# A change to a kernel

A Trainium2 kernel in raw Bass. Each change is traced through the code before it is run; then its result is given, and at the end why.

## The inputs

From the reference program:

~~~python
kernel_name = 'mk_adaln_ffn_d2_seqx_r4_fc2c5a'
~~~

The reference program's inputs, by name, type and shape:

~~~text
x: float32 [128, 64, 256]
cond_1024: float32 [128, 256]
L0_cond_W: float32 [256, 512]
L0_cond_b: float32 [256]
L0_cond_alpha: float32 [256]
L0_ffn_clip_x: float32 [1]
L0_ffn_clip_down: float32 [1]
L0_ffn_w_gate: float32 [704, 256]
L0_ffn_w_up: float32 [704, 256]
L0_ffn_w_down: float32 [256, 704]
L1_cond_w_q: float32 [256, 256]
L1_cond_b_q: float32 [256]
L1_cond_w_k: float32 [256, 256]
L1_cond_b_k: float32 [256]
L1_cond_w_v: float32 [256, 256]
L1_cond_b_v: float32 [256]
L1_cond_w_o: float32 [256, 256]
L1_cond_b_o: float32 [256]
L1_cond_w_f1: float32 [256, 1024]
L1_cond_b_f1: float32 [1024]
L1_cond_w_f2: float32 [1024, 256]
L1_cond_b_f2: float32 [256]
L1_cond_w_ada: float32 [256, 1536]
L1_cond_b_ada: float32 [1536]
L1_ffn_weight: float32 [256, 256]
L1_ffn_bias: float32 [256]
~~~

## The kernel

This version passes the check below. Parts that the changes do not touch are left out, as marked.

~~~python
import math
from contextlib import ExitStack
import numpy as np
import concourse.bass as bass
from concourse import mybir
F32 = mybir.dt.float32
BF16 = mybir.dt.bfloat16
I32 = mybir.dt.int32
I8 = mybir.dt.int8
F8 = mybir.dt.float8e4
ALU = mybir.AluOpType
ACT = mybir.ActivationFunctionType
AX = mybir.AxisListType
P = 128
B, T, D = 128, 64, 256
C = D // P
ROWS = B * T
INNER = 704
IC = -(-INNER // P)
FF = 1024
FC = FF // P
HEADS, HD = 16, 16
PAIRS = HEADS // 2
NG = 16
GR = ROWS // NG
GT = GR // P
GB = GR // T
BLK = 32
NBLK = D // BLK
EPAIRS = GB // 2
# ... lines 31 to 34 left out
MAX_TANH = float(np.float32(1.0 - 1e-5))
CLIP = math.atanh(MAX_TANH)
# ... lines 37 to 48 left out
class Chain:
    def __init__(self, eng, sem, base=0):
        self.eng, self.sem, self.base, self.n = eng, sem, base, 0
    def add(self, ins):
        ins.then_inc(self.sem, 1)
        self.n += 1
    def wait(self, back=0):
        self.eng.wait_ge(self.sem, self.base + (self.n - back))
    def do(self, ins):
        self.add(ins)
        self.wait()
# ... lines 60 to 74 left out
def recurrence(nc, dr, k):
# ... lines 76 to 80 left out
    with ctx:
# ... lines 82 to 155 left out
        def _(sp):
# ... lines 157 to 181 left out
            for n in range(T // H):
                half = n % 2
# ... lines 184 to 203 left out
                        last = nc.tensor.transpose(gsum[0][half][:, at:at + P], w0[:, oc, ic * P:(ic + 1) * P], k["ident"][:, :])
# ... lines 205 to 207 left out
                last = nc.tensor.transpose(gsum[1][0][:, cc * P:(cc + 1) * P], cond[:, cc * P:(cc + 1) * P], k["ident"][:, :])
# ... lines 209 to 223 left out
            def transpose(t):
                if t % H == 0:
                    pe.wait_ge(x_loaded[(t % U) // H], (t // U + 1) * 16)
                if t >= 2:
                    pe.wait_ge(xt_ready, t - 1)
                for c in range(C):
                    last = nc.tensor.transpose(xps[t % 2][:, c * P:(c + 1) * P], xrow[:, t % U, c * P:(c + 1) * P], k["ident"][:, :])
                last.then_inc(x_turned, 1)
# ... lines 232 to 253 left out
                        last = nc.tensor.transpose(turned[0][:, cc * D + rc * P:cc * D + (rc + 1) * P], wmq[:, rc, cc * P:(cc + 1) * P], k["ident"][:, :])
# ... lines 255 to 417 left out
                nc.vector.tensor_reduce(out=k["mask"][:, a:a + 1], in_=k["ident"][:, :].rearrange("p (g a d) -> p g a d", a=2, d=HD)[:, :, a, :],
                                        axis=AX.XY, op=ALU.add).then_inc(fold_step, 1)
# ... lines 420 to 474 left out
def hidden(nc, dr, k):
    ctx = ExitStack()
    with ctx:
# ... lines 478 to 572 left out
            nc.tensor.transpose(pg[0][:, 0:P], wide[:, :], k["ident"][:, :]).then_inc(turned, 1)
# ... lines 574 to 598 left out
            nc.tensor.transpose(pg[0][:, 0:P], wide[:, :], k["ident"][:, :]).then_inc(turned, 1)
        @block.scalar
        def _(act):
# ... lines 602 to 611 left out
            for g in range(NG):
                for j in range(IC):
# ... lines 614 to 618 left out
                    if j in BY_POOL:
                        if g >= 1:
                            act.wait_ge(pool_hid, (g - 1) * len(BY_POOL) + BY_POOL.index(j) + 1)
                        nc.scalar.activation(up[:, BY_POOL.index(j), :], pu[n % NB][:, :], ACT.Copy,
                                             scale=k["wxscale"][:, IC + j:IC + j + 1]).then_inc(up_ready, 1)
# ... lines 624 to 683 left out
def ffn(nc, dr, k):
    ctx = ExitStack()
    with ctx:
# ... lines 687 to 784 left out
        def _(pe):
# ... lines 786 to 789 left out
                    last = nc.tensor.transpose(pmt[:, D + rc * P:D + (rc + 1) * P], f1[:, f % 2, rc, :], k["ident"][:, :])
# ... lines 791 to 798 left out
            for n in range(NG):
                for half in range(2):
# ... lines 801 to 803 left out
                    for r in range(2):
                        rows = slice((2 * half + r) * P, (2 * half + r + 1) * P)
# ... lines 806 to 824 left out
                    last = nc.tensor.matmul(pmt[h * T:(h + 1) * T, v * T:(v + 1) * T], mvt[:, :, v], k["ident"][:, :].rearrange("p (m h) -> p h m", h=2)[:, h, :],
                                            start=True, stop=True)
# ... lines 827 to 857 left out
        def _(pool):
# ... lines 859 to 865 left out
            def add_x(n, half):
# ... lines 867 to 869 left out
                rows = xout[:, n % 3, 2 * half:2 * half + 2, :]
# ... lines 871 to 879 left out
        def _(dve):
# ... lines 881 to 909 left out
            for n in range(NG + 3):
                if n >= 3 and n % 2 and (n - 3) // 2 < FC:
                    add_bias((n - 3) // 2)
                if n == 4:
                    dve.wait_ge(b1_loaded, 16)
                    nc.vector.tensor_tensor_reduce(out=junkb[:, :], in0=b1c[:, :], in1=b1c[:, :], scale=1.0, scalar=0.0, op0=ALU.mult, op1=ALU.add,
                                                   accum_out=bsq[:, :]).then_inc(bsq_ready, 1)
# ... lines 917 to 937 left out
class NormScales:
# ... lines 939 to 993 left out
    def vector_norm(self, dve):
        nc, k, t = self.nc, self.k, self.v
        mean, scale, shift = k["mv"][:, self.cols, 0], k["ln"][:, self.cols, 0], k["ln"][:, self.cols, 1]
# ... lines 997 to 1030 left out
        self.first, self.parts, self.ones, self.eps2 = tiles["first"], tiles["parts"], tiles["ones"], tiles["eps2"]
        self.bmax, self.brec, self.junk, self.sc = tiles["bmax"], tiles["brec"], tiles["junk"], tiles["sc"]
        self.fT, self.fW, self.fM = tiles["fT"], tiles["fW"], tiles["fM"]
        self.S = {n: t[:, :] for n, t in self.sc.items()}
    def x1_row(self, g, j):
        return self.k["x1"][:, g * GT + j, :]
MLP_SMALL = ("un2", "lu", "ru", "su", "quad", "q2", "lq", "rq", "s1", "yn2", "ly", "ry", "sy", "sy2", "an2", "am2", "xa",
# ... lines 1038 to 1044 left out
class MlpOnPool:
# ... lines 1046 to 1048 left out
        pool, S, s = self.pool, self.z.S, self.s
# ... lines 1050 to 1054 left out
        pool, S, s = self.pool, self.z.S, self.s
# ... lines 1056 to 1058 left out
        pool.tensor_scalar(S["sy"], S["ry"], CLIP, 1.0, ALU.mult, ALU.min).then_inc(s["sy_ready"], 1)
    def scaled_norms(self, g):
        pool, S, s = self.pool, self.z.S, self.s
# ... lines 1062 to 1069 left out
        pool, S, s, sq = self.pool, self.z.S, self.s, self.k["sq"]
# ... lines 1071 to 1080 left out
    def gate_step(self, g):
        pool, S, s, sq = self.pool, self.z.S, self.s, self.k["sq"]
        ps = Small(self.nc, Chain(pool, s["pool_gate"], 8 * g))
        pool.wait_ge(s["pool_pre"], 4 * (g + 1))
        if g >= 1:
            pool.wait_ge(s["pool_top"], g)
            pool.wait_ge(s["mob_ready"], g)
        pool.wait_ge(s["act_tail"], 8 * g + 6)
        ps.tt(S["th"], S["om"], S["inv"], ALU.mult)
        ps.tt(S["den"], sq[:, g * GT:(g + 1) * GT, 0], S["th"], ALU.mult)
        ps.tt(S["den"], S["den"], S["xs"], ALU.add)
        ps.tt(S["den"], S["den"], S["th"], ALU.mult)
        ps.c.wait()
        pool.tensor_scalar(S["den"], S["den"], 1.0, EPS, ALU.add, ALU.max).then_inc(s["den_ready"], 1)
        ps.c.add(pool.tensor_tensor(S["top"], S["xs"], S["th"], ALU.add))
        ps.c.add(pool.tensor_tensor(S["k"], S["w"], S["th"], ALU.mult))
        ps.tt(S["top"], S["top"], S["th"], ALU.mult)
        ps.ts(S["top"], S["top"], 1.0, 1.0, ALU.mult, ALU.add)
        assert ps.c.n == 8
    def factors(self, g):
        pool, S, s = self.pool, self.z.S, self.s
# ... lines 1102 to 1107 left out
        pool.tensor_tensor(S["A"], S["top"], S["iden"], ALU.mult).then_inc(s["pool_top"], 1)
# ... lines 1109 to 1119 left out
        pool.tensor_tensor(self.blocks(z.q0), self.blocks(z.x2), self.spread(z.brec), ALU.mult, saturate=False).then_inc(s["v_ready"], 1)
# ... lines 1121 to 1142 left out
                last = nc.tensor.transpose(z.fT[:, c * GR + j * P:c * GR + (j + 1) * P], z.u[g % 2][:, j, c * P:(c + 1) * P], k["ident"][:, :])
# ... lines 1144 to 1169 left out
                last = nc.tensor.transpose(z.fM[:, c * GR + j * P:c * GR + (j + 1) * P], z.xd[:, j, c * P:(c + 1) * P], k["ident"][:, :])
# ... lines 1171 to 1180 left out
class MlpOnScalar:
# ... lines 1182 to 1184 left out
        nc, act, z, s, S = self.nc, self.act, self.z, self.s, self.z.S
# ... lines 1186 to 1197 left out
        nc, act, s, S = self.nc, self.act, self.s, self.z.S
# ... lines 1199 to 1204 left out
    def norms_y(self, g):
        nc, act, z, s, S = self.nc, self.act, self.z, self.s, self.z.S
        if g == 0 and self.t:
            act.wait_ge(self.t["pv_ready"], NG * EPAIRS)
        for j in range(GT):
# ... lines 1210 to 1212 left out
            nc.scalar.activation(z.junk[2], z.y2[:, j, :], ACT.Square, accum_out=z.sc["yn2"][:, j:j + 1]).then_inc(s["yn_ready"], 1)
        act.wait_ge(s["yn_ready"], (g + 1) * GT)
        if g >= 1:
            act.wait_ge(s["sy_ready"], g)
# ... lines 1217 to 1219 left out
    def norms_a(self, g):
        nc, act, z, s = self.nc, self.act, self.z, self.s
        act.wait_ge(s["a_ready"], g + 1)
        for j in range(GT):
# ... lines 1224 to 1227 left out
            nc.scalar.activation(z.junk[1], z.a[g % 2][:, j, :], ACT.Square, accum_out=z.sc["an2"][:, j:j + 1]).then_inc(s["an_ready"], 1)
    def tanh_parts(self, g):
        nc, act, z, s, S = self.nc, self.act, self.z, self.s, self.z.S
# ... lines 1231 to 1241 left out
    def inverse(self, g):
        nc, act, s, S = self.nc, self.act, self.s, self.z.S
        act.wait_ge(s["den_ready"], g + 1)
        if g >= 1:
            act.wait_ge(s["mob_ready"], g)
# ... lines 1247 to 1250 left out
    def scaled_u(self, g):
        nc, act, z, s = self.nc, self.act, self.z, self.s
        act.wait_ge(s["su_ready"], g + 1)
        for j in range(GT):
            nc.scalar.activation(z.u[g % 2][:, j, :], z.u[g % 2][:, j, :], ACT.Copy, scale=z.sc["su"][:, j:j + 1]).then_inc(s["us_ready"], 1)
    def turned_u(self, g):
        nc, act, z, s = self.nc, self.act, self.z, self.s
        act.wait_ge(s["utp_ready"], g + 1)
        if g >= 1:
            act.wait_ge(s["w_ready"], g * GT)
        elif self.t:
            act.wait_ge(self.t["qkv_ready"], NG * GT)
        for c in range(C):
            nc.scalar.activation(z.ut[:, c, :], z.fT[:, c * GR:(c + 1) * GR], ACT.Copy).then_inc(s["ut_ready"], 1)
    def scaled_a(self, g):
        nc, act, z, s = self.nc, self.act, self.z, self.s
        act.wait_ge(s["mob_ready"], g + 1)
        act.wait_ge(s["xa_ready"], (g + 1) * GT)
        for j in range(GT):
            nc.scalar.activation(z.a[g % 2][:, j, :], z.a[g % 2][:, j, :], ACT.Copy, scale=z.sc["B"][:, j:j + 1]).then_inc(s["ab_ready"], 1)
    def turned_xd(self, g):
# ... lines 1272 to 1275 left out
        elif self.t:
            act.wait_ge(self.t["score_ready"], NG * EPAIRS)
        for c in range(C):
            nc.scalar.activation(z.xdt[:, c, :], z.fM[:, c * GR:(c + 1) * GR], ACT.Copy).then_inc(s["xdt_ready"], 1)
class MlpOnVector:
# ... lines 1281 to 1298 left out
    def modulate(self, g):
        nc, dve, z, s = self.nc, self.dve, self.z, self.s
        u = z.u[g % 2]
        dve.wait_ge(s["xh_ready"], (g + 1) * GT)
        dve.wait_ge(s["sc_loaded"], (g + 1) * 32)
        nc.vector.tensor_tensor(u, u, z.scb[:, :, :], ALU.mult).then_inc(s["um_ready"], 1)
    def quads(self, g):
        nc, dve, k, z, s, S = self.nc, self.dve, self.k, self.z, self.s, self.z.S
        for j in range(GT):
# ... lines 1308 to 1312 left out
            nc.vector.tensor_tensor_reduce(out=z.junk[4], in0=z.fW[:, j, D:2 * D], in1=z.u[g % 2][:, j, :], scale=1.0, scalar=0.0,
                                           op0=ALU.mult, op1=ALU.add, accum_out=z.sc["quad"][:, j:j + 1]).then_inc(s["quad_ready"], 1)
# ... lines 1315 to 1318 left out
    def outer(self, g):
        nc, dve, k, z, s, S = self.nc, self.dve, self.k, self.z, self.s, self.z.S
        dve.wait_ge(s["act_q"], 2 * (g + 1))
        if g >= 1:
            dve.wait_ge(s["y2_ready"], g * GT)
        nc.vector.tensor_scalar(S["s1"], S["rq"], CLIP, 1.0, ALU.mult, ALU.min).then_inc(s["s1_ready"], 1)
        dve.wait_ge(s["s1_ready"], g + 1)
        if g >= 1:
# ... lines 1327 to 1333 stand in the diff
            nc.vector.scalar_tensor_tensor(z.y2[:, j, :], z.fW[:, j, 0:D], z.sc["s1"][:, j:j + 1], k["b2"][:, :], ALU.mult, ALU.add).then_inc(s["y2_ready"], 1)
    def gated(self, g):
        nc, dve, z, s = self.nc, self.dve, self.z, self.s
        dve.wait_ge(s["y2_ready"], (g + 1) * GT)
        dve.wait_ge(s["gb_loaded"], (g + 1) * 32)
# ... lines 1339 to 1341 left out
    def gate_sums(self, g):
        nc, dve, z, s = self.nc, self.dve, self.z, self.s
        dve.wait_ge(s["a_ready"], g + 1)
        for j in range(GT):
# ... lines 1346 to 1349 left out
            nc.vector.tensor_tensor_reduce(out=z.junk[3], in0=z.a[g % 2][:, j, :], in1=z.x1_row(g, j), scale=2.0, scalar=0.0,
                                           op0=ALU.mult, op1=ALU.add, accum_out=z.sc["xa"][:, j:j + 1]).then_inc(s["xa_ready"], 1)
    def moved(self, g):
        nc, dve, z, s = self.nc, self.dve, self.z, self.s
        if g >= 1:
            dve.wait_ge(s["v_ready"], g)
        elif self.t:
            dve.wait_ge(self.t["qbd_loaded"], NG * 64)
        dve.wait_ge(s["pool_top"], g + 1)
        for j in range(GT):
            dve.wait_ge(s["ab_ready"], g * GT + j + 1)
            nc.vector.scalar_tensor_tensor(z.x2[:, j, :], z.x1_row(g, j), z.sc["A"][:, j:j + 1], z.a[g % 2][:, j, :], ALU.mult, ALU.add).then_inc(s["x2_ready"], 1)
# ... lines 1362 to 1374 left out
    def result(self, g):
        nc, dve, z, s = self.nc, self.dve, self.z, self.s
        for h in range(2):
            dve.wait_ge(s["mx_ready"], 2 * g + h + 1)
            if h == 0:
# ... lines 1380 to 1382 left out
                elif self.t:
                    dve.wait_ge(self.t["score_ready"], NG * EPAIRS)
# ... lines 1385 to 1408 left out
def attention_mlp(nc, dr, k, out):
    ctx = ExitStack()
    with ctx:
# ... lines 1412 to 1422 left out
        qk = m.sb("qk", [P, GT, 2 * D])
        qt = m.sb("qt", [P, C, GR])
        qbd = m.sb("qbd", [P, C, 4, GR])
        kpar = m.sb("kpar", [P, C, GB, 2, T])
# ... lines 1427 to 1430 left out
        ot = m.sb("ot", [P, C, GB, T])
        yo = m.sb("yo", [P, GT, D])
        a = m.sb("a", [P, GT, D])
        gb = m.sb("gb", [P, GT, D])
        xb = m.sb("xb", [P, GT, D])
        junk1 = m.sb("junk1", [P, D], BF16)
        junk2 = m.sb("junk2", [P, D], BF16)
# ... lines 1438 to 1440 left out
        NH = GT * 3 * HEADS
# ... lines 1442 to 1444 left out
        fac = m.sb("fac", [P, 3 * GT, HEADS])
        eps2 = m.sb("eps2", [P, 1])
        sc = {n: m.sb("s_" + n, [P, GT]) for n in ("un2", "lu", "ru", "su", "yn2", "ly", "ry", "sy", "sy2", "an2", "am2", "xa", "la", "rn", "n", "e", "l1", "inv", "ld", "iden",
                                                    "num", "den", "th", "k", "A", "B")}
        S = {n: t[:, :] for n, t in sc.items()}
        fA = m.ps("fA", [P, 1024])
        fB = m.ps("fB", [P, 1024])
        bank = m.ps("bk", [P, GT, 512])
# ... lines 1453 to 1460 stand in the diff
        for tag in ("_x", "_a", "_b"):
            s.update({n + tag: m.sem(n + tag) for n in NORM_SIGNALS})
        N = ROWS // P
        def rows4(flat, at):
            return flat[:, at:at + GT * D].rearrange("p (j d) -> p j d", d=D)
        flat_o = o[:, :, :].rearrange("p e d -> p (e d)")
        rden = o[:, :, :].rearrange("p (n e) d -> p n (e d)", e=2)
        flat_ot = ot[:, :, :, :].rearrange("p c e t -> p (c e t)")
# ... lines 1469 to 1471 left out
        flat_qk = qk[:, :, :].rearrange("p j w -> p (j w)")
# ... lines 1473 to 1477 left out
        flat_kpar = kpar[:, :, :, :, :].rearrange("p c e a t -> p (c e a t)")
        flat_vbd = vbd[:, :, :, :, :].rearrange("p j h q w -> p (j h q w)")
        z = MlpTiles(k, u=(u[:, :, :], xf[:, :, :]), a=(rows4(flat_y, GT * D), rows4(flat_y, 2 * GT * D)), scb=scb[:, :, :], shb=shb[:, :, :],
# ... lines 1481 to 1486 left out
                     sc={n: m.sb("z_" + n, [P, GT]) for n in MLP_SMALL}, fT=fA, fW=bank, fM=fB)
# ... lines 1488 to 1494 left out
        def once(stage, g):
            if 0 <= g < NG and (stage.__func__, g) not in issued:
                issued.add((stage.__func__, g))
                stage(g)
# ... lines 1499 to 1506 left out
        def by_batch(x):
            return x.rearrange("p (b t) -> p b t", t=T)
        @block.sync
        def _(sp):
# ... lines 1511 to 1543 left out
            for i in range(NG + 1):
                head, front, mid, tail = stages(i)
# ... lines 1546 to 1552 left out
                if i == NG:
                    sp.wait_ge(s["hs_ready"], NG * GT)
# ... lines 1555 to 1559 left out
                if front:
                    sp.wait_ge(s["qts_ready"], (i + 1) * C)
# ... lines 1562 to 1566 left out
                if mid:
                    if i >= 2:
                        sp.wait_ge(s["x1_ready"], (i - 1) * GT)
                    sp.dma_start(xb[:, :, :], row_group(k["x_dram"], i - 1)).then_inc(s["xb_loaded"], 16)
            sp.wait_ge(s["score_ready"], NG * EPAIRS)
# ... lines 1572 to 1583 left out
        def _(pool):
            clear(pool, k["spent"])
            start = Chain(pool, s["pool_start"])
            for t, v in ((eps2[:, :], EPS * EPS), (ones[:, :], 1.0)):
# ... lines 1588 to 1593 left out
            pool.memset(sc["e"][:, 0:1], 0.0).then_inc(s["const_ready"], 1)
# ... lines 1595 to 1602 left out
                pool.wait_ge(s["um_ready"], g + 1)
                pool.wait_ge(s["sh_loaded"], (g + 1) * 32)
                pool.tensor_tensor(u[:, :, :], u[:, :, :], shb[:, :, :], ALU.add).then_inc(s["u_ready"], 1)
            def clip_u(g):
                pool.wait_ge(s["act_u"], 2 * (g + 1))
# ... lines 1608 to 1613 stand in the diff
                ps.tt(S["sy2"], S["sy"], S["sy"], ALU.mult)
                pool.wait_ge(s["an_ready"], (g + 1) * GT)
                if g >= 1:
                    pool.wait_ge(s["act_tail"], 8 * g - 2)
                ps.tt(S["am2"], S["sy2"], S["an2"], ALU.mult, s["am_ready"])
            def gate_step(i):
                g = i - 2
                ps = Small(nc, Chain(pool, s["pool_tail"], g * 13 + 1))
                pool.wait_ge(s["act_tail"], 8 * g + 6)
                pool.wait_ge(s["xa_ready"], (g + 1) * GT)
                ps.ts(S["num"], S["e"], -1.0, 1.0, ALU.mult, ALU.add)
                ps.tt(S["th"], S["num"], S["inv"], ALU.mult)
                ps.tt(S["k"], S["th"], S["rn"], ALU.mult)
                ps.tt(S["th"], S["th"], S["th"], ALU.mult)
                ps.tt(S["k"], S["k"], S["sy"], ALU.mult)
                ps.tt(S["num"], S["k"], S["xa"], ALU.mult)
                ps.ts(S["num"], S["num"], 2.0, 1.0, ALU.mult, ALU.add)
                ps.tt(S["den"], k["sq"][:, g * GT:(g + 1) * GT, 0], S["th"], ALU.mult)
                ps.tt(S["den"], S["den"], S["num"], ALU.add)
                ps.c.wait()
                pool.tensor_scalar(S["den"], S["den"], EPS, 0.0, ALU.max, ALU.add).then_inc(s["den_ready"], 1)
                ps.tt(S["num"], S["num"], S["th"], ALU.add)
                ps.tt(S["k"], S["k"], k["sq"][:, g * GT:(g + 1) * GT, 1], ALU.mult)
                ps.c.wait()
                pool.wait_ge(s["act_tail"], 8 * g + 8)
                ps.tt(S["A"], S["num"], S["iden"], ALU.mult)
                ps.tt(S["B"], S["k"], S["iden"], ALU.mult, s["mob_ready"])
                assert ps.c.n == 12
# ... lines 1642 to 1644 left out
            start.do(pool.memset(headsum[0:T, 0:HD], 1.0))
            pool.memset(headsum[T:2 * T, HD:2 * HD], 1.0).then_inc(s["zero_ready"], 1)
            pool.wait_ge(s["zero_ready"], 1)
            clip_u(0)
            for i in range(NG + 1):
                head, front, mid, tail = stages(i)
# ... lines 1651 to 1682 stand in the diff
                once(second.scaled_norms, i - 2)
                once(second.products, i - 4)
                once(second.clip_u, i)
                once(second.prepared, i - 2)
                once(second.gate_step, i - 2)
                once(second.quotients, i - 3)
                once(second.factors, i - 2)
                if i == 1:
                    scaled_norms(NG - 1)
                    gate_step(NG + 1)
                once(second.clip_y, i - 1)
        @block.tensor
        def _(pe):
            second = MlpOnTensor(nc, pe, k, z, zs, s)
            def turn_x(g):
                pe.wait_ge(s["u_ready"], g + 1)
                if g >= 1:
                    pe.wait_ge(s["y_ready"], g * GT - 1)
                for c in range(C):
                    for j in range(GT):
                        last = nc.tensor.transpose(fA[:, c * GR + j * P:c * GR + (j + 1) * P], u[:, j, c * P:(c + 1) * P], k["ident"][:, :])
                last.then_inc(s["xt_ready"], 1)
            def turn(i):
                head, front, mid, tail = stages(i)
# ... lines 1707 to 1713 stand in the diff
                        for c in range(C):
                            for r in range(2):
                                rows, at = slice(r * T, (r + 1) * T), (e % 2 * C + c) * 2 * T
                                last = nc.tensor.matmul(bk[r][:, at:at + 2 * T], kpar[rows, c, e, :, :].rearrange("p a t -> p (a t)"),
                                                        qbd[rows, c, 2 * r:2 * r + 2, e * T:(e + 1) * T], start=True, stop=True)
                    last.then_inc(s["score_ready"], 1)
                def values(n):
                    if n == 0:
                        pe.wait_ge(s["vbd_ready"], i * 4)
                    if n >= 2:
                        pe.wait_ge(s["o_ready"], (i - 1) * EPAIRS + n - 1)
                    pe.wait_ge(s["exp_ready"], (i - 1) * EPAIRS + n + 1)
                    for h in range(2):
                        for c in range(C):
                            for q in range(4):
                                x = h * C + c
                                nc.tensor.matmul(bk[2 + n % 2][VW * q:VW * (q + 1), x * T:(x + 1) * T], vbd[:, n, h, 4 * c + q, :],
                                                 pt_pairs[n % 2][:, q // 2, x, q % 2, :], start=True, stop=True)
                    for q in range(4):
                        last = nc.tensor.matmul(bk[2 + n % 2][VW * q:VW * (q + 1), VALS:2 * VALS], headsum[:, :],
                                                pt_pairs[n % 2][:, q // 2, :, q % 2, :], start=True, stop=True)
                    last.then_inc(s["pv_ready"], 1)
                def products(j):
                    if j == 0:
                        pe.wait_ge(s["ut_ready"], (i + 1) * C)
                    if j == 1 and i >= 2:
                        pe.wait_ge(s["yo_ready"], (i - 1) * C)
                    if j >= 2:
                        pe.wait_ge(s["y_ready"], i * GT + (j - 1))
                    dst = (fA, fB)[j % 2]
# ... lines 1744 to 1748 left out
                if front:
                    products(0)
                if mid:
                    scores(0)
                if front:
                    products(1)
                if mid:
                    values(0)
                if front:
                    products(2)
                if mid:
# ... lines 1760 to 1804 stand in the diff
                turn(i)
            for i in range(NG + 5):
                once(second.mixed, i - 5)
                once(second.wide, i - 1)
                once(second.turn_xd, i - 4)
                once(second.turn_u, i)
        @block.scalar
        def _(act):
# ... lines 1813 to 1818 left out
            def squares_u(g):
                act.wait_ge(s["u_ready"], g + 1)
                for j in range(GT):
                    if g >= 1 or j:
                        act.wait_ge(s["un_ready"], g * GT + j)
                    nc.scalar.activation(junk1[:, :], u[:, j, :], ACT.Square, accum_out=sc["un2"][:, j:j + 1]).then_inc(s["un_ready"], 1)
            def turned_u(g):
                act.wait_ge(s["xt_ready"], g + 1)
                if g >= 1:
                    act.wait_ge(s["qkv_ready"], g * GT)
                for c in range(C):
                    nc.scalar.activation(ut[:, c, :], fA[:, c * GR:(c + 1) * GR], ACT.Copy).then_inc(s["ut_ready"], 1)
            def norms_u(g):
                act.wait_ge(s["un_ready"], (g + 1) * GT)
                if g >= 1:
                    act.wait_ge(s["su_ready"], g)
                c = Chain(act, s["act_u"], 2 * g)
                c.do(nc.scalar.activation(S["lu"], S["un2"], ACT.Ln, bias=eps2[:, 0:1]))
# ... lines 1837 to 1842 stand in the diff
                        act.wait_ge(s["hs_ready"], i * GT + (j - 1))
                    nc.scalar.activation(ysq[:, j % 2, :], y[:, j, :], ACT.Square).then_inc(s["ysq_ready"], 1)
                def exponentials(n):
                    act.wait_ge(s["score_ready"], (i - 1) * EPAIRS + (n + 1))
                    if n >= 2:
                        act.wait_ge(s["pv_ready"], (i - 1) * EPAIRS + (n - 1))
                    nc.scalar.activation(pt[n % 2], bank[:, 0:2, :].rearrange("p r n -> p (r n)"), ACT.Exp, scale=1.0 / math.sqrt(HD)).then_inc(s["exp_ready"], 1)
                def inverse_sums(n):
                    act.wait_ge(s["pv_ready"], (i - 1) * EPAIRS + (n + 1))
                    nc.scalar.activation(rden[:, n, :], bk[2 + n % 2][:, VALS:2 * VALS], ACT.Ln).then_inc(s["dln_ready"], 1)
                    act.wait_ge(s["dln_ready"], (i - 1) * EPAIRS + (n + 1))
                    nc.scalar.activation(rden[:, n, :], rden[:, n, :], ACT.Exp, scale=-1.0).then_inc(s["rden_ready"], 1)
                g = i - 2
                c = Chain(act, s["act_tail"], 8 * g)
                def norms_a():
                    for j in range(GT):
# ... lines 1859 to 1864 left out
                        nc.scalar.activation(junk3[:, :], a[:, j, :], ACT.Square, accum_out=sc["an2"][:, j:j + 1]).then_inc(s["an_ready"], 1)
                def tanh_parts():
                    act.wait_ge(s["am_ready"], g + 1)
                    if g >= 1:
                        act.wait_ge(s["mob_ready"], g)
                    c.do(nc.scalar.activation(S["la"], S["am2"], ACT.Ln, bias=eps2[:, 0:1]))
                    c.add(nc.scalar.activation(S["rn"], S["la"], ACT.Exp, scale=-0.5))
                    c.do(nc.scalar.activation(S["n"], S["la"], ACT.Exp, scale=0.5))
                    c.do(nc.scalar.activation(S["e"], S["n"], ACT.Exp, scale=-2.0))
                    c.do(nc.scalar.activation(S["l1"], S["e"], ACT.Ln, bias=ones[:, 0:1]))
                    c.add(nc.scalar.activation(S["inv"], S["l1"], ACT.Exp, scale=-1.0))
                def inverse():
                    act.wait_ge(s["den_ready"], g + 1)
                    c.do(nc.scalar.activation(S["ld"], S["den"], ACT.Ln))
                    c.add(nc.scalar.activation(S["iden"], S["ld"], ACT.Exp, scale=-1.0))
                def scaled_a():
                    act.wait_ge(s["mob_ready"], g + 1)
                    for j in range(GT):
                        nc.scalar.activation(x1_row(g, j), a[:, j, :], ACT.Copy, scale=sc["B"][:, j:j + 1]).then_inc(s["ab_ready"], 1)
                if i == NG + 1:
# ... lines 1885 to 1912 stand in the diff
                if front:
                    act.wait_ge(s["tot_ready"], i + 1)
                    nc.scalar.activation(rnh[:, :], hsum[:, :], ACT.Ln, bias=eps2[:, 0:1]).then_inc(s["lnh_ready"], 1)
                    act.wait_ge(s["lnh_ready"], i + 1)
                    nc.scalar.activation(rnh[:, :], rnh[:, :], ACT.Exp, scale=-0.5).then_inc(s["rn_ready"], 1)
                if i == NG:
                    once(second.scaled_u, 0)
                if mid:
                    exponentials(3)
# ... lines 1922 to 1937 stand in the diff
                    for c_ in range(C):
                        act.wait_ge(s["qkt_ready"], i * (2 * C) + (c_ + 1))
# ... lines 1940 to 1947 stand in the diff
                                                 scale=k["mask"][:, par:par + 1]).then_inc(s["kpar_ready"], 1)
# ... lines 1949 to 1967 stand in the diff
            for i in range(NG + 1):
                turn(i)
            last_gate = turn(NG + 1)
            for i in range(NG + 5):
# ... lines 1972 to 1984 left out
                once(second.turned_u, i - 1)
# ... lines 1986 to 1995 left out
        def _(dve):
# ... lines 1997 to 2002 left out
            def modulate(g):
                dve.wait_ge(s["xhat_ready"], (g + 1) * GT)
                dve.wait_ge(s["sc_loaded"], (g + 1) * 32)
                nc.vector.tensor_tensor(u[:, :, :], u[:, :, :], scb[:, :, :], ALU.mult).then_inc(s["um_ready"], 1)
            def turn(i):
                head, front, mid, tail = stages(i)
                def gated():
                    dve.wait_ge(s["yo_ready"], (i - 1) * C)
                    dve.wait_ge(s["gb_loaded"], (i - 1) * 32)
                    dve.wait_ge(s["xb_loaded"], (i - 1) * 16)
                    if i >= 3:
                        dve.wait_ge(s["ab_ready"], (i - 2) * GT)
                    nc.vector.tensor_tensor(a[:, :, :], yo[:, :, :], gb[:, :, :], ALU.mult).then_inc(s["a_ready"], 1)
                    dve.wait_ge(s["a_ready"], i - 1)
                    for j in range(GT):
                        if i >= 3 or j:
                            dve.wait_ge(s["xa_ready"], (i - 2) * GT + j)
                        nc.vector.tensor_tensor_reduce(out=junk4[:, :], in0=a[:, j, :], in1=xb[:, j, :], scale=1.0, scalar=0.0,
                                                       op0=ALU.mult, op1=ALU.add, accum_out=sc["xa"][:, j:j + 1]).then_inc(s["xa_ready"], 1)
                def product(j):
                    dst = (fA, fB)[j % 2]
                    if j == 0:
                        dve.wait_ge(s["su_ready"], i + 1)
                        if mid:
                            dve.wait_ge(s["vbd_ready"], i * 4)
                    dve.wait_ge(s["qkv_ready"], i * GT + (j + 1))
                    nc.vector.scalar_tensor_tensor(y[:, j, :], dst[:, 0:QKV], sc["su"][:, j:j + 1], k["bqkv"][:, :], ALU.mult, ALU.add).then_inc(s["y_ready"], 1)
                def head_norms(j):
                    dve.wait_ge(s["ysq_ready"], i * GT + (j + 1))
                    nc.vector.tensor_reduce(out=hsum[:, j * 3 * HEADS:(j + 1) * 3 * HEADS], in_=ysq[:, j % 2, :].rearrange("p (h d) -> p h d", d=HD),
                                            axis=AX.X, op=ALU.add).then_inc(s["hs_ready"], 1)
                def outputs(n):
                    dve.wait_ge(s["rden_ready"], (i - 1) * EPAIRS + (n + 1))
                    nc.vector.tensor_tensor(ot[:, :, 2 * n:2 * n + 2, :].rearrange("p c e t -> p e c t"),
                                            bk[2 + n % 2][:, 0:VALS].rearrange("p (e c t) -> p e c t", c=C, t=T),
                                            rden[:, n, :].rearrange("p (e c t) -> p e c t", c=C, t=T), ALU.mult).then_inc(s["o_ready"], 1)
                def moved():
                    for j in range(GT):
                        dve.wait_ge(s["ab_ready"], (i - 2) * GT + (j + 1))
                        nc.vector.scalar_tensor_tensor(x1_row(i - 2, j), xb[:, j, :], sc["A"][:, j:j + 1], x1_row(i - 2, j), ALU.mult, ALU.add).then_inc(s["x1_ready"], 1)
                def moments():
                    for j in range(GT):
                        dve.wait_ge(s["x1_ready"], (i - 2) * GT + (j + 1))
# ... lines 2046 to 2051 left out
                if i == NG + 1:
                    return {"gated": gated, "moved": moved, "moments": moments}
                if front:
                    product(0)
                if tail:
                    gated()
                if i == NG:
                    once(second.norm, 0)
                    once(second.modulate, 0)
# ... lines 2061 to 2066 stand in the diff
                if i == NG - 1:
                    scales_a.vector_squares(dve)
# ... lines 2069 to 2076 stand in the diff
                    head_norms(3)
                    dve.wait_ge(s["hs_ready"], (i + 1) * GT)
                    nc.vector.tensor_reduce(out=hsum[:, NH:], in_=hsum[:, 0:NH].rearrange("p (v h) -> p v h", h=HEADS), axis=AX.X, op=ALU.add).then_inc(s["tot_ready"], 1)
                if mid:
                    outputs(1)
                if i == NG - 1:
                    scales_a.vector_quotient(dve)
                if front:
                    dve.wait_ge(s["rn_ready"], i + 1)
                    nc.vector.tensor_scalar(sb[:, :], rnh[:, NH:], CLIP * TO_HEADS, TO_HEADS, ALU.mult, ALU.min).then_inc(s["sb_ready"], 1)
# ... lines 2087 to 2095 stand in the diff
                    once(second.norm, 1)
                    once(second.modulate, 1)
# ... lines 2098 to 2103 stand in the diff
                                dve.wait_ge(s["fac_ready"], i + 1)
                                if i == 0:
                                    dve.wait_ge(s["zero_ready"], 1)
                                if mid:
                                    dve.wait_ge(s["pv_ready"], i * EPAIRS)
                            nc.vector.tensor_tensor(vbd[w, :, h, :, a_ * HD:(a_ + 1) * HD],
# ... lines 2110 to 2115 stand in the diff
                        if i >= 2 and c == 0:
                            dve.wait_ge(s["a_ready"], i - 1)
                            dve.wait_ge(s["yn_ready"], (i - 1) * GT)
                        nc.vector.scalar_tensor_tensor(yo[:, 2 * c:2 * c + 2, :], fB[:, c * 512:(c + 1) * 512].rearrange("p (j d) -> p j d", j=2), FROM_HEADS,
                                                       k["bo"][:, :].unsqueeze(1).broadcast_to([P, 2, D]), ALU.mult, ALU.add).then_inc(s["yo_ready"], 1)
                if tail:
# ... lines 2122 to 2128 left out
            modulate(0)
# ... lines 2130 to 2160 left out
def build(nc, dr, out):
    ctx = ExitStack()
    with ctx:
        def keep(name, shape, dt=F32):
            return ctx.enter_context(nc.sbuf_tensor("k_" + name, shape, dt))
        N = ROWS // P
# ... lines 2167 to 2181 left out
        with ExitStack() as layer0:
# ... lines 2183 to 2193 left out
            with nc.sbuf_tensor("k_hs", [P, NG, C, GR], F32) as hs:
                k["hs"] = hs
                recurrence(nc, dr, k)
                with nc.sbuf_tensor("k_own", [P, 5, IC, GR], F32) as own:
# ... lines 2198 to 2200 left out
        with nc.sbuf_tensor("k_x1", [P, N, D], F32) as x1:
# ... lines 2202 to 2222 left out
~~~

## The check

Each version is built for the chip and then run in the instruction-level simulator with its race detector on. The run must end, and the outputs must be finite and agree with the reference within bounds. A version can fail by a data race, a semaphore race, a deadlock, NaN or inf, wrong values, a read of memory that it has not written, or a refusal by the build. The simulator fills memory that was never written with NaN and refuses most reads of bytes that still belong to an earlier tile. The race detector takes semaphore waits and drains, with what follows from them, as order. Queue order serves between TensorE's matmuls and transposes, except in the row-tile case below; on another engine it does not order a compute instruction's write after an earlier compute instruction's read, whatever the distance. It also counts as data races, when nothing orders them, two engines on one PSUM bank and 32-partition quadrant, reads included; two matmuls from different row tiles of one tiling mode into one bank and quadrant; and two Pool instructions in which different Q7 cores both read or both write the same 16 partitions, the cores being counted from each operand's start partition. A wait on an engine's compute instruction covers its earlier compute instructions. Most reads of SBUF or PSUM bytes last written under another tensor's name are refused, padding included.

## Change 1, to the kernel above

~~~diff
--- before.py
+++ after.py
@@ -1327,7 +1327,7 @@
             dve.wait_ge(s["a_ready"], g)
             dve.wait_ge(s["yn_ready"], g * GT)
         elif self.t:
-            dve.wait_ge(self.t["qk_ready"], NG * GT)
+            dve.wait_ge(self.t["qk_ready"], NG * (GT // 2))
             dve.wait_ge(self.t["ysq_ready"], NG * GT)
             dve.wait_ge(self.t["vbd_ready"], NG * 4)
         for j in range(GT):
@@ -1453,8 +1453,8 @@
         bk = [bank[:, i, :] for i in range(GT)]
         names = ("xf_loaded", "xb_loaded", "gb_loaded", "sc_loaded", "sh_loaded", "qbd_loaded", "pool_start", "const_ready", "pool_tail", "act_tail", "act_u", "act_y",
                  "xhat_ready", "um_ready", "u_ready", "xt_ready", "ut_ready", "un_ready", "su_ready", "qkv_ready",
-                 "y_ready", "ysq_ready", "hs_ready", "tot_ready", "lnh_ready", "rn_ready", "sb_ready", "fac_ready", "qk_ready",
-                 "vbd_ready", "qkt_ready", "qts_ready", "kpar_ready", "xs_ready", "score_ready", "exp_ready", "pv_ready", "rden_ready",
+                 "y_ready", "ysq_ready", "hs_ready", "tot_ready", "lnh_ready", "rn_ready", "sb_ready", "fac_ready", "qk_ready", "qk_dve", "kpar_dve",
+                 "vbd_ready", "qkt_ready", "qts_ready", "kpar_ready", "score_ready", "exp_ready", "pv_ready", "rden_ready",
                  "o_ready", "dln_ready", "yop_ready", "yo_ready", "yn_ready", "sy_ready", "a_ready", "an_ready", "am_ready",
                  "xa_ready", "den_ready", "mob_ready", "ab_ready", "x1_ready", "bst_ready", "mv_ready", "zero_ready")
         s = {n: m.sem(n) for n in names}
@@ -1608,6 +1608,11 @@
                 if g >= 1:
                     pool.wait_ge(s["y_ready"], g * GT)
                 pool.tensor_scalar(S["su"], S["ru"], CLIP, 1.0, ALU.mult, ALU.min).then_inc(s["su_ready"], 1)
+            def scaled_y(i):
+                pool.wait_ge(s["act_y"], 2 * i)
+                if i >= 2:
+                    pool.wait_ge(s["mob_ready"], i - 1)
+                pool.tensor_scalar(S["sy"], S["ry"], CLIP, 1.0, ALU.mult, ALU.min).then_inc(s["sy_ready"], 1)
             def scaled_norms(g):
                 ps = Small(nc, Chain(pool, s["pool_tail"], g * 13))
                 pool.wait_ge(s["sy_ready"], g + 1)
@@ -1651,32 +1656,26 @@
                 if head:
                     norm(i + 1)
                 if tail:
+                    scaled_y(i - 1)
                     scaled_norms(i - 2)
-                    gate_step(i)
                 if head:
                     shift(i + 1)
+                if tail:
+                    gate_step(i)
                 if front:
                     pool.wait_ge(s["fac_ready"], i + 1)
                     if i >= 1:
                         pool.wait_ge(s["qkt_ready"], i * 2 * C)
-                    for j in range(GT):
+                    for j in range(GT // 2):
                         pool.tensor_tensor(qk[:, j, :].rearrange("p (h d) -> p h d", d=HD), y[:, j, 0:2 * D].rearrange("p (h d) -> p h d", d=HD),
                                            fac[:, 3 * j:3 * j + 2, :].rearrange("p q h -> p (q h)").unsqueeze(2).broadcast_to([P, 2 * HEADS, HD]),
                                            ALU.mult).then_inc(s["qk_ready"], 1)
                 if i == NG:
                     once(second.clip_u, 0)
-                if tail:
-                    pool.wait_ge(s["ab_ready"], (i - 1) * GT)
-                    pool.wait_ge(s["xs_ready"], (i - 1) * GT)
-                    rows = k["x1"][:, (i - 2) * GT:(i - 1) * GT, :]
-                    pool.tensor_tensor(rows, rows, xb[:, :, :], ALU.add).then_inc(s["x1_ready"], GT)
                 if head:
                     clip_u(i + 1)
-                if mid:
-                    pool.wait_ge(s["act_y"], 2 * i)
-                    if i >= 2:
-                        pool.wait_ge(s["mob_ready"], i - 1)
-                    pool.tensor_scalar(S["sy"], S["ry"], CLIP, 1.0, ALU.mult, ALU.min).then_inc(s["sy_ready"], 1)
+                if i == NG:
+                    scaled_y(i)
                 if i == NG:
                     once(second.clip_u, 1)
             for i in range(NG + 4):
@@ -1707,7 +1706,8 @@
                 def scores(n):
                     if n == 0:
                         pe.wait_ge(s["qbd_loaded"], i * (4 * 16))
-                        pe.wait_ge(s["kpar_ready"], i * (2 * C))
+                        pe.wait_ge(s["kpar_ready"], i * C)
+                        pe.wait_ge(s["kpar_dve"], i * C)
                     else:
                         pe.wait_ge(s["exp_ready"], (i - 1) * EPAIRS + n)
                     for e in (2 * n, 2 * n + 1):
@@ -1760,45 +1760,50 @@
                     scores(1)
                 if front:
                     products(3)
+                def turn_qk(half):
+                    for j in range(GT):
+                        if half == 0 and j < GT // 2:
+                            pe.wait_ge(s["qk_ready"], i * (GT // 2) + j + 1)
+                        elif half == 0:
+                            pe.wait_ge(s["qk_dve"], i * (GT // 2) + j - GT // 2 + 1)
+                        for b in (2 * half, 2 * half + 1):
+                            last = nc.tensor.transpose(bk[b][:, j * P:(j + 1) * P], qk[:, j, b * P:(b + 1) * P], k["ident"][:, :])
+                            if j == GT - 1:
+                                last.then_inc(s["qkt_ready"], 1)
+                def out_product(j):
+                    if front and j == 0:
+                        pe.wait_ge(s["y_ready"], (i + 1) * GT)
+                    pe.wait_ge(s["o_ready"], (i - 1) * EPAIRS + j + 1)
+                    for c in range(C):
+                        last = nc.tensor.matmul(fB[:, j * D:(j + 1) * D], ot[:, c, 2 * j:2 * j + 2, :].rearrange("p e t -> p (e t)"), k["wo"][:, c, :],
+                                                start=(c == 0), stop=(c == C - 1))
+                    if j % 2:
+                        last.then_inc(s["yop_ready"], 1)
                 if mid:
-                    for n in range(2, EPAIRS):
-                        scores(n)
-                        values(n - 1)
+                    scores(2)
+                    values(1)
+                    scores(3)
                 if i == NG:
                     once(second.turn_u, 0)
                 if head:
                     turn_x(i + 1)
                 if mid:
-                    values(EPAIRS - 1)
-                def turn_qk(half):
-                    for j in range(GT):
-                        if half == 0:
-                            pe.wait_ge(s["qk_ready"], i * GT + j + 1)
-                        for b in (2 * half, 2 * half + 1):
-                            last = nc.tensor.transpose(bk[b][:, j * P:(j + 1) * P], qk[:, j, b * P:(b + 1) * P], k["ident"][:, :])
-                            if j == GT - 1:
-                                last.then_inc(s["qkt_ready"], 1)
-                def out_products(half):
-                    if front and half == 0:
-                        pe.wait_ge(s["y_ready"], (i + 1) * GT)
-                    for j in (2 * half, 2 * half + 1):
-                        pe.wait_ge(s["o_ready"], (i - 1) * EPAIRS + j + 1)
-                        for c in range(C):
-                            last = nc.tensor.matmul(fB[:, j * D:(j + 1) * D], ot[:, c, 2 * j:2 * j + 2, :].rearrange("p e t -> p (e t)"), k["wo"][:, c, :],
-                                                    start=(c == 0), stop=(c == C - 1))
-                    last.then_inc(s["yop_ready"], 1)
+                    values(2)
+                    out_product(0)
+                    out_product(1)
+                    values(3)
                 if front:
                     if mid:
                         pe.wait_ge(s["exp_ready"], i * EPAIRS)
                     turn_qk(0)
                 if mid:
-                    out_products(0)
+                    out_product(2)
                 if front:
                     if mid:
                         pe.wait_ge(s["o_ready"], i * EPAIRS)
                     turn_qk(1)
                 if mid:
-                    out_products(1)
+                    out_product(3)
             pe.wait_ge(s["const_ready"], 1)
             turn_x(0)
             for i in range(NG + 1):
@@ -1837,6 +1842,18 @@
                 c.add(nc.scalar.activation(S["ru"], S["lu"], ACT.Exp, scale=-0.5))
             def turn(i):
                 head, front, mid, tail = stages(i)
+                def squares_yo(i):
+                    for j in range(GT):
+                        act.wait_ge(s["yo_ready"], (i - 1) * C + (j // 2 + 1))
+                        if i >= 2 or j:
+                            act.wait_ge(s["yn_ready"], (i - 1) * GT + j)
+                        nc.scalar.activation(junk2[:, :], yo[:, j, :], ACT.Square, accum_out=sc["yn2"][:, j:j + 1]).then_inc(s["yn_ready"], 1)
+                    cy = Chain(act, s["act_y"], 2 * (i - 1))
+                    act.wait_ge(s["yn_ready"], i * GT)
+                    if i >= 2:
+                        act.wait_ge(s["sy_ready"], i - 1)
+                    cy.do(nc.scalar.activation(S["ly"], S["yn2"], ACT.Ln, bias=eps2[:, 0:1]))
+                    cy.add(nc.scalar.activation(S["ry"], S["ly"], ACT.Exp, scale=-0.5))
                 def square_y(j):
                     act.wait_ge(s["y_ready"], i * GT + (j + 1))
                     if i >= 1 or j >= 2:
@@ -1885,28 +1902,31 @@
                     return {"norms_a": norms_a, "tanh_parts": tanh_parts, "inverse": inverse, "scaled_a": scaled_a}
                 if mid:
                     exponentials(0)
+                if i >= 2:
+                    squares_yo(i - 1)
                 if front:
                     square_y(0)
-                if tail and i <= NG:
+                if tail:
                     norms_a()
                 if front:
                     square_y(1)
                 if mid:
                     inverse_sums(0)
-                if tail and i <= NG:
+                if tail:
                     tanh_parts()
                 if mid:
                     exponentials(1)
                 if front:
                     square_y(2)
+                if mid:
+                    exponentials(2)
+                if front:
+                    square_y(3)
                 if i == NG - 1:
                     scales_a.scalar_norms(act)
-                if tail and i <= NG:
+                if tail:
                     inverse()
-                if front:
-                    square_y(3)
                 if mid:
-                    exponentials(2)
                     inverse_sums(1)
                 if i == NG:
                     once(second.norms_u, 0)
@@ -1922,16 +1942,10 @@
                     inverse_sums(2)
                 if i == NG - 1:
                     scales_a.scalar_log(act)
-                if tail and i <= NG:
+                if tail:
                     scaled_a()
-                    for j in range(GT):
-                        nc.scalar.activation(xb[:, j, :], xb[:, j, :], ACT.Copy, scale=sc["A"][:, j:j + 1]).then_inc(s["xs_ready"], 1)
-                if head:
-                    turned_u(i + 1)
-                if i == NG:
-                    once(second.turned_u, 0)
                 if mid:
-                    inverse_sums(EPAIRS - 1)
+                    inverse_sums(3)
                 if i == NG - 1:
                     scales_a.scalar_root(act)
                 if front:
@@ -1940,8 +1954,12 @@
                         if i >= 1 and c_ == 0:
                             act.wait_ge(s["qbd_loaded"], i * (4 * 16))
                         nc.scalar.activation(qt[:, c_, :], bk[c_][:, :], ACT.Copy).then_inc(s["qts_ready"], 1)
-                if front:
-                    for c_ in range(C):
+                if head:
+                    turned_u(i + 1)
+                if i == NG:
+                    once(second.turned_u, 0)
+                if front:
+                    for c_ in range(1):
                         act.wait_ge(s["qkt_ready"], i * (2 * C) + (C + c_ + 1))
                         for par in range(2):
                             nc.scalar.activation(kpar[:, c_, :, par, :], by_batch(bk[C + c_][:, :]), ACT.Copy,
@@ -1949,19 +1967,8 @@
                 if head:
                     squares_u(i + 1)
                     norms_u(i + 1)
-                if mid:
-                    for j in range(GT):
-                        act.wait_ge(s["yo_ready"], (i - 1) * C + (j // 2 + 1))
-                        if i >= 2 or j:
-                            act.wait_ge(s["yn_ready"], (i - 1) * GT + j)
-                        nc.scalar.activation(junk2[:, :], yo[:, j, :], ACT.Square, accum_out=sc["yn2"][:, j:j + 1]).then_inc(s["yn_ready"], 1)
-                if mid:
-                    cy = Chain(act, s["act_y"], 2 * (i - 1))
-                    act.wait_ge(s["yn_ready"], i * GT)
-                    if i >= 2:
-                        act.wait_ge(s["sy_ready"], i - 1)
-                    cy.do(nc.scalar.activation(S["ly"], S["yn2"], ACT.Ln, bias=eps2[:, 0:1]))
-                    cy.add(nc.scalar.activation(S["ry"], S["ly"], ACT.Exp, scale=-0.5))
+                if i == NG:
+                    squares_yo(i)
             turned_u(0)
             squares_u(0)
             norms_u(0)
@@ -2061,6 +2068,9 @@
                     once(second.shift, 0)
                 if front:
                     product(1)
+                if head:
+                    modulate(i + 1)
+                if front:
                     head_norms(0)
                 if mid:
                     outputs(0)
@@ -2069,8 +2079,6 @@
                 if front:
                     product(2)
                     head_norms(1)
-                if head:
-                    modulate(i + 1)
                 if front:
                     product(3)
                     head_norms(2)
@@ -2087,9 +2095,20 @@
                     dve.wait_ge(s["sb_ready"], i + 1)
                     nc.vector.scalar_tensor_tensor(fac[:, :, :], rnh[:, 0:NH].rearrange("p (v h) -> p v h", h=HEADS), CLIP,
                                                    sb[:, :].unsqueeze(2).broadcast_to([P, 3 * GT, HEADS]), ALU.mult, ALU.min).then_inc(s["fac_ready"], 1)
+                if front:
+                    dve.wait_ge(s["fac_ready"], i + 1)
+                    if i >= 1:
+                        dve.wait_ge(s["qkt_ready"], i * 2 * C)
+                    for j in range(GT // 2, GT):
+                        nc.vector.tensor_tensor(qk[:, j, :].rearrange("p (h d) -> p h d", d=HD), y[:, j, 0:2 * D].rearrange("p (h d) -> p h d", d=HD),
+                                                fac[:, 3 * j:3 * j + 2, :].rearrange("p q h -> p (q h)").unsqueeze(2).broadcast_to([P, 2 * HEADS, HD]),
+                                                ALU.mult).then_inc(s["qk_dve"], 1)
                 if mid:
                     outputs(2)
+                if not front and mid:
                     outputs(3)
+                if tail:
+                    moved()
                 if i == NG - 1:
                     scales_a.vector_scale(dve)
                 if i == NG:
@@ -2098,6 +2117,8 @@
                     once(second.shift, 1)
                 if front:
                     for a_ in range(2):
+                        if a_ == 1 and mid:
+                            outputs(3)
                         for h in range(2):
                             r, w = slice(h * T, (h + 1) * T), slice(a_ * T, (a_ + 1) * T)
                             if a_ == 0 and h == 0:
@@ -2110,6 +2131,11 @@
                                                     y[r, :, 2 * D:].rearrange("p j (q a d) -> p j q a d", a=2, d=HD)[:, :, :, a_, :],
                                                     fac[r, :, :].rearrange("p (j v) (q a) -> p j v q a", v=3, a=2)[:, :, 2, :, a_].unsqueeze(3).broadcast_to([T, GT, PAIRS, HD]),
                                                     ALU.mult).then_inc(s["vbd_ready"], 1)
+                if front:
+                    for c in (1,):
+                        dve.wait_ge(s["qkt_ready"], i * (2 * C) + (C + c + 1))
+                        for par in range(2):
+                            nc.vector.tensor_scalar(kpar[:, c, :, par, :], by_batch(bk[C + c][:, :]), k["mask"][:, par:par + 1], None, ALU.mult).then_inc(s["kpar_dve"], 1)
                 if mid:
                     for c in range(C):
                         dve.wait_ge(s["yop_ready"], (i - 1) * C + (c + 1))
~~~

### Trace

1. Hunks in order.
- `outer`: `qk_ready` threshold NG*GT=64 becomes NG*2=32.
- Names: `qk_dve` and `kpar_dve` added, `xs_ready` removed.
- Pool: `scaled_y` added. `shift(i+1)` precedes `gate_step(i)`. Pool's qk covers j=0,1. The x1 add is removed.
- PE: `scores(0)` waits on kpar split 2+2. `turn_qk` waits on two semaphores. `out_product(j)` is issued singly. `turn_x` precedes `values(2)`.
- ACT: `squares_yo` moves to the next turn (at NG also to the end). `exponentials(2)` and `square_y(3)` come earlier. The scaling of xb by A is removed. `turned_u` comes later. kpar covers c=0 only.
- DVE: `modulate` comes earlier. qk j=2,3, `moved()` and kpar c=1 are added. `outputs(3)` sits inside the vbd loop.

2. `outer` writes `z.y2`. Do all old reads of y finish first? Pool signals `qk_ready` twice per turn over 16 turns, 32 in all, so the threshold is reachable and exact. The DVE reads of y (`y[:, j, 0:2 * D]`, j=2,3) precede the vbd instructions of the same turn. `outer` waits `vbd_ready` at 64, which is 4 per turn, and a wait covers that engine's earlier instructions. Those reads are ordered.

3. qk in a middle turn, i=5. Pool and DVE both wait `fac_ready` 6 and `qkt_ready` 20. That count is 4 per turn, so turn 4's transposes are done with qk. PE waits `qk_ready` 11 and 12, then `qk_dve` 11 and 12. Each producer adds two per turn, so the last trip (i=15) reaches 32 and 32.
Next turn's overwrite of y by `product(0)` waits `su_ready`, which Pool raises in `clip_u` after its qk work, and `vbd_ready`, after the DVE's qk. The fac write comes later on the same DVE queue, behind those waits. Both are closed.

4. kpar. ACT writes c=0 for two parities and DVE writes c=1 for two, so each semaphore gains 2 per turn. `scores(0)` at i=5 waits for 10 on each, and C=2 makes `i * C`=10.
Could DVE overwrite kpar while turn i's scores still read it? Its wait is `qkt_ready` i*4+4, the last transpose of `turn_qk(1)`, which PE issues after `scores(3)`. The wait covers those reads.
The instruction reads bk[3] from PSUM with a [P,1] scalar and writes SBUF. bk[3] viewed by batch is [128,8,64], and the output slice has the same shape. VectorE may read PSUM, and the fp32 result lands in SBUF. ACT reads bk[2], another bank. Next turn's `values(1)` writes bk[3] behind the PE wait on `kpar_dve` in `scores(0)`. No bank is shared.

5. `outputs(3)` after the first half of vbd. vbd's first write waits `pv_ready` i*EPAIRS, so no earlier matmul still reads vbd. `outputs(3)` needs `rden_ready` from `inverse_sums(3)`, which needs `values(3)`. PE issues that before `turn_qk(0)`, and its slot wait is only o+2. `turn_qk(1)` waits `o_ready` i*EPAIRS before overwriting bk[2], bk[3]. DVE then waits on `qkt_ready` for kpar only after `outputs(3)` is issued, so no cycle forms.

6. Is there a cycle through the earlier `turn_x`? At i=5 PE stops on `u_ready` 7. Pool reaches `shift(6)` after `scaled_y(4)` and `scaled_norms(3)`. These need `act_y` 8 and `an_ready` 16. ACT supplies `act_y` 8 in `squares_yo(4)` after `exponentials(0)`, and `an_ready` 16 in `norms_a` after `square_y(0)`, with `a_ready` from DVE's `gated`. DVE reaches `modulate(6)` after `product(1)`, which needs `products(1)`, issued by PE well before `turn_x`. Nothing there waits on `values(2)`.
ACT's later `inverse` waits on Pool's `gate_step`, which needs `tanh_parts` and xa, both already issued. `exponentials(3)` needs `scores(3)`, placed before `turn_x`, and pv+2 from `values(1)`. The chain advances. The stage predicate and the `sc_loaded` DMA lines are left out; what is printed has no back edge.

7. ACT and DVE later in the turn. `moved` needs `ab_ready`. `scaled_a` follows `inverse_sums(2)`, which needs `values(2)` and thus o+1, already given. DVE's `outputs(2)` needs rden 3, also before `scaled_a`. `out_product(2)` needs o+3, which DVE supplies before `moved`. At i=15, `vector_scale` precedes `outputs(3)`. ACT's `scalar_root` follows `inverse_sums(3)`, whose pv comes from `values(3)`, independent of `outputs(3)`. No cycle shows.

8. sy and yn2. In turn i, `squares_yo(i-1)` reads yo written in turn i-1. The DVE overwrite of yo in turn i waits `yn_ready` (i-1)*GT, which is this call's count. ry: `squares_yo(i-1)` waits `sy_ready` i-2, from `scaled_y(i-2)` one turn earlier. `scaled_y(i-1)` waits `mob_ready` i-2, raised by the previous `gate_step` after its reads of sy.
Calls 1..15 come from turns 2..16, and call 16 from the two `i == NG` branches, giving `sy_ready` 16 for `scaled_norms(NG-1)`. At NG, `scaled_y(16)` waits `mob_ready` 15, which `gate_step(16)` (g=14) gives. The group is i-2 on both sides.

9. x1. Before: x1 = a*B + (xb*A). Now `moved` computes xb*A + x1_row with ACT's a*B in place, so the values agree. `x1_ready` still gains 4 per turn, and sp waits (i-1)*GT before reloading xb. At i=5 that is 16, reached by turn 5's `moved` (groups 0 to 3). The earlier xa reads of xb are on the same DVE queue and covered by that wait.
Who now protects `sc["A"]`, once read by ACT, from Pool's next write? Pool's next `gate_step` waits `xa_ready` (g+1)*GT. Those are signalled by the next turn's `gated`, after this turn's `moved` on DVE. The read is covered. The A value itself reaches DVE through mob, then `ab_ready`.

10. fB and ot. `out_product(0)` waits `y_ready` (i+1)*GT, so `product(3)` has read fB. At i=NG, where that wait is absent, the wait on `outputs(0)` of turn NG covers the DVE's earlier yo reads of fB. `yop_ready` rises after j=1 and j=3; each pair fills one 2 KiB bank, so DVE reads bank 0 while PE writes bank 1. ot slots are written by `outputs(j)` before `out_product(j)` reads them. Values keep their bank waits (o+1, o+2), and inverse sums theirs on `pv_ready`.

11. fA, ut and pt. `turned_u` later on ACT still waits `xt_ready` and `qkv_ready`, and `products(0)` waits `ut_ready`. `exponentials(2)` writes pt[0] after pv+1. Next turn's `exponentials(0)` follows a score that PE issued after the previous `values(2)`. At NG, second's `turn_u(0)` precedes `values(2)`, and its sources on ACT (`norms_u`, `scaled_u`) precede `exponentials(3)`, needing Pool's `gate_step(16)` and `clip_u` and DVE's `shift`. `scores(3)` needs exp 3, already issued.

12. `xs_ready` loses its producer and its only printed wait together. Semaphore growth is net one, and no SBUF or PSUM tile is added. Left-out lines that might use `kpar_ready` cannot be checked.

13. No fault was found. The riskiest new access is DVE's read of `sc["A"]` in `moved` beside Pool's rewrite, closed by `pool.wait_ge(s["xa_ready"], (g + 1) * GT)`. Next is the DVE read of bk[3], closed by the PE wait on `kpar_dve`. The forecast is a pass, with residual risk in the reordered waits and the unprinted lines.

Verdict before the run: it passes the check (chance of passing: 85 in 100).

### Result

The version passed the check. It also gave the right result on a Trainium2 chip.

## Why change 1 passed

A near version deadlocked:

~~~text
DeadlockException: Deadlock detected!
simulate(): machine quiescent with 44 timeline(s) still parked — deadlock:
  core 0 I-11316: parked on SemWait { wait: SyncWait { sync_type: semaphore, id: 102, ant_name: Some("t_z_y2_ready"), wait_mode: sem_ge_imm, wait_value: Some(1), wait_reg: None }, receive_overhead_ns: 29 }
  core 0 I-13994: parked on SemWait { wait: SyncWait { sync_type: semaphore, id: 102, ant_name: Some("t_z_y2_ready"), wait_mode: sem_ge_imm, wait_value: Some(1), wait_reg: None }, receive_overhead_ns: 8 }
[cut]
~~~

From that version to this one:

~~~diff
--- before.py
+++ after.py
@@ -1328,5 +1328,5 @@
             dve.wait_ge(s["yn_ready"], g * GT)
         elif self.t:
-            dve.wait_ge(self.t["qk_ready"], NG * GT)
+            dve.wait_ge(self.t["qk_ready"], NG * (GT // 2))
             dve.wait_ge(self.t["ysq_ready"], NG * GT)
             dve.wait_ge(self.t["vbd_ready"], NG * 4)
~~~

The easiest place to break is the count that `outer` waits for. With `GT` = 4 and `NG` = 16, the passing kernel's Pool loop `for j in range(GT)` raised `qk_ready` 64 times, and `dve.wait_ge(self.t["qk_ready"], NG * GT)` matched it. The Pool loop is now `range(GT // 2)`: two per turn, 32 in all, while the DVE half signals `qk_dve`. The line that keeps this right is `NG * (GT // 2)` = 32.

The near version differs only there. It still waited for 64, which no printed increment can reach, so `outer(0)` never issues the instructions that raise `y2_ready`. The message shows timelines parked on `t_z_y2_ready` for value 1, its first increment. Those are likely downstream waiters; the shown part does not name the `qk_ready` wait itself.

Dropping to 32 loses no order. The DVE's qk instructions for j=2,3 precede its vbd instructions in each turn, and `outer` also waits `vbd_ready` at `NG * 4` = 64, four per turn. The check's rule decides both: a wait must be reachable by its increments, and a wait on an engine's compute instruction covers its earlier compute instructions.

The trace in hindsight. The forecast was right. Step 2 decided it: it counted two Pool signals per turn over 16 turns, 32 in all, and found the DVE half covered by `vbd_ready` at 64. The near run confirms that the old value of 64 would hang. Step 2 took `z.y2` to lie over y, but the line that places it is left out; the vbd wait covers the DVE's earlier reads of y and writes of qk alike. Step 6 rested partly on the unprinted stage predicate and DMA lines, and step 12 left unseen uses of `kpar_ready` open. The simulator pass settles those for the simulator's schedule, and the chip run gave the right result.

To carry over. When part of a loop moves to another engine with its own semaphore, recount every wait on the old semaphore, including waits in a later phase, and check that the moved part is still ordered before whatever those waits guarded.
